# Reordering of the per-step work on the vector and scalar engines, with the degree roots on GPSIMD split per graph slot

A Trainium2 kernel in raw Bass, reviewed for correctness before it was run.

## The reference

~~~python
import numpy as np
import jax
import jax.numpy as jnp
def _softmax(x, axis=-1):
    return jax.nn.softmax(x, axis=axis)
def _gelu(x):
    return jax.nn.gelu(x, approximate=True)
def _silu(x):
    return jax.nn.silu(x)
def _sigmoid(x):
    return jax.nn.sigmoid(x)
def _layernorm(x, axis=-1, eps=1e-05):
    m = jnp.mean(x, axis=axis, keepdims=True)
    v = jnp.var(x, axis=axis, keepdims=True)
    return (x - m) / jnp.sqrt(v + eps)
def _scatter_add(tgt, idx, src, axis=0):
    return tgt.at[idx].add(src)
def _segment_sum(src, seg, n):
    return jax.ops.segment_sum(src, seg, n)
kernel_name = 'mk_adj_resnorm_d4_adj_r2_fe28ea'
def setup_inputs(seed: int=0):
    np.random.seed(seed)
    _w = jnp.asarray
    def _rec_inputs():
        import jax
        import jax.numpy as jnp
        _gk = jax.random.key(seed)
        x = -0.0005207 + 1.001 * jax.random.normal(jax.random.fold_in(_gk, 1), (16, 512, 64), jnp.float32)
        _w = (1.0 + jnp.arange(512, dtype=jnp.float32)) ** (-0.5)
        _w = _w / _w.mean()
        _pij = jnp.clip(0.03125 * _w[:, None] * _w[None, :], 0.0, 1.0)
        _a = jax.random.uniform(jax.random.fold_in(_gk, 2), (16, 512, 512)) < _pij
        _a = jnp.logical_or(_a, jnp.eye(512, dtype=bool))
        _af = _a.astype(jnp.float32)
        _af = _af * jax.random.uniform(jax.random.fold_in(_gk, 3), (16, 512, 512), jnp.float32, 0.05, 1)
        adj = _af
        return (x, adj)
    x, adj = _rec_inputs()
    def _L0_gnn_setup():
        import jax, jax.numpy as jnp
        import numpy as np
        key = jax.random.key(seed)
        k1, k2 = jax.random.split(key)
        B, N, D = (8, 2048, 64)
        x = jax.random.normal(k1, (B, N, D), dtype=jnp.float32)
        A = jax.random.uniform(k2, (B, N, N), dtype=jnp.float32)
        return {'x': x, 'A': A}
    _L0_gnn_all = _L0_gnn_setup()
    _L0_gnn_in = {k: v for k, v in _L0_gnn_all.items() if k in ()}
    del _L0_gnn_all
    def _L1_gnn_setup():
        import jax, jax.numpy as jnp
        import numpy as np
        B, N, F_IN, F_OUT = (32, 1024, 64, 64)
        key = jax.random.key(seed)
        k1, k2, k3 = jax.random.split(key, 3)
        vertices = jax.random.normal(k1, (B, N, F_IN), dtype=jnp.float32)
        g_mat = jax.random.uniform(k2, (B, N, N), dtype=jnp.float32)
        W = jax.random.normal(k3, (F_OUT, F_IN), dtype=jnp.float32) * (1.0 / np.sqrt(F_IN))
        return {'vertices': vertices, 'g_mat': g_mat, 'W': W}
    _L1_gnn_all = _L1_gnn_setup()
    _L1_gnn_in = {k: v for k, v in _L1_gnn_all.items() if k in ('W',)}
    del _L1_gnn_all
    def _L2_gnn_setup():
        import jax, jax.numpy as jnp
        import numpy as np
        K_ORDERS = 4
        def _cheb_forward(inputs, graph, weight, bias):
            B, N, C = inputs.shape
            eye = jnp.eye(N, dtype=graph.dtype)
            d = jnp.sum(graph, axis=-1) ** (-0.5)
            L = eye[None] - d[:, :, None] * graph * d[:, None, :]
            polys = [jnp.broadcast_to(eye, (B, N, N)), L]
            for _ in range(2, K_ORDERS):
                polys.append(2.0 * jnp.matmul(L, polys[-1]) - polys[-2])
            mul_L = jnp.stack(polys[:K_ORDERS], axis=0)
            prop = jnp.einsum('kbnm,bmc->kbnc', mul_L, inputs)
            out = jnp.einsum('kbnc,kcd->bnd', prop, weight[:, 0])
            return out + bias
        key = jax.random.key(seed)
        k1, k2, k3 = jax.random.split(key, 3)
        B, N, C, D = (8, 512, 64, 64)
        inputs = jax.random.normal(k1, (B, N, C), dtype=jnp.float32)
        graph = jax.random.uniform(k2, (B, N, N), dtype=jnp.float32)
        weight = jax.random.normal(k3, (K_ORDERS, 1, C, D), dtype=jnp.float32) * (2.0 / (C + D)) ** 0.5
        bias = jnp.zeros((1, 1, D), dtype=jnp.float32)
        return {'inputs': inputs, 'graph': graph, 'weight': weight, 'bias': bias}
    _L2_gnn_all = _L2_gnn_setup()
    _L2_gnn_in = {k: v for k, v in _L2_gnn_all.items() if k in ('weight', 'bias')}
    del _L2_gnn_all
    def _L3_gnn_setup():
        import jax, jax.numpy as jnp
        import numpy as np
        B, L, F = (8, 2048, 64)
        key = jax.random.key(seed)
        k1, k2, k3, k4 = jax.random.split(key, 4)
        text = jax.random.normal(k1, (B, L, F), dtype=jnp.float32)
        adj = jax.random.uniform(k2, (B, L, L), dtype=jnp.float32)
        weight = jax.random.normal(k3, (F, F), dtype=jnp.float32) * (1.0 / np.sqrt(F))
        bias = jax.random.normal(k4, (F,), dtype=jnp.float32) * 0.01
        return {'text': text, 'adj': adj, 'weight': weight, 'bias': bias}
    _L3_gnn_all = _L3_gnn_setup()
    _L3_gnn_in = {k: v for k, v in _L3_gnn_all.items() if k in ('weight', 'bias')}
    del _L3_gnn_all
    return {'x': x, 'adj': adj, 'L1_gnn_W': _L1_gnn_in['W'], 'L2_gnn_weight': _L2_gnn_in['weight'], 'L2_gnn_bias': _L2_gnn_in['bias'], 'L3_gnn_weight': _L3_gnn_in['weight'], 'L3_gnn_bias': _L3_gnn_in['bias']}
def reference(x, adj, L1_gnn_W, L2_gnn_weight, L2_gnn_bias, L3_gnn_weight, L3_gnn_bias):
    import jax
    import jax.numpy as jnp
    def _L0_gnn_ref(x, A):
        import jax, jax.numpy as jnp
        import numpy as np
        deg = jnp.clip(jnp.sum(A, axis=2, keepdims=True), 1.0, None)
        A_norm = A / deg
        messages = jnp.matmul(A_norm, x)
        return messages
    def _L1_gnn_ref(vertices, g_mat, W):
        import jax, jax.numpy as jnp
        import numpy as np
        B, N, F_IN, F_OUT = (32, 1024, 64, 64)
        agg = jnp.einsum('bnm,bmf->bnf', g_mat, vertices)
        out = jnp.einsum('bnf,of->bno', agg, W)
        return out
    def _L2_gnn_ref(inputs, graph, weight, bias):
        import jax, jax.numpy as jnp
        import numpy as np
        K_ORDERS = 4
        def _cheb_forward(inputs, graph, weight, bias):
            B, N, C = inputs.shape
            eye = jnp.eye(N, dtype=graph.dtype)
            d = jnp.sum(graph, axis=-1) ** (-0.5)
            L = eye[None] - d[:, :, None] * graph * d[:, None, :]
            polys = [jnp.broadcast_to(eye, (B, N, N)), L]
            for _ in range(2, K_ORDERS):
                polys.append(2.0 * jnp.matmul(L, polys[-1]) - polys[-2])
            mul_L = jnp.stack(polys[:K_ORDERS], axis=0)
            prop = jnp.einsum('kbnm,bmc->kbnc', mul_L, inputs)
            out = jnp.einsum('kbnc,kcd->bnd', prop, weight[:, 0])
            return out + bias
        return _cheb_forward(inputs, graph, weight, bias)
    def _L3_gnn_ref(text, adj, weight, bias):
        import jax, jax.numpy as jnp
        import numpy as np
        B, L, F = (8, 2048, 64)
        hidden = jnp.einsum('blf,fo->blo', text, weight)
        out = jnp.einsum('bij,bjo->bio', adj, hidden)
        return out + bias
    x = _layernorm(x + _L0_gnn_ref(x, adj), axis=-1)
    x = _layernorm(x + _L1_gnn_ref(x, adj, L1_gnn_W), axis=-1)
    x = _layernorm(x + _L2_gnn_ref(x, adj, L2_gnn_weight, L2_gnn_bias), axis=-1)
    x = _layernorm(x + _L3_gnn_ref(x, adj, L3_gnn_weight, L3_gnn_bias), axis=-1)
    return x
_drawn_inputs = setup_inputs
def setup_inputs(seed=0):
    import zlib
    import numpy as np
    out = dict(_drawn_inputs(seed))
    spreads = {'L2_gnn_bias': (0.0, 0.1)}
    factors = {'L3_gnn_bias': 8.0}
    for name, (base, spread) in spreads.items():
        noise = np.random.default_rng([zlib.crc32(name.encode()), seed]).standard_normal(out[name].shape)
        drawn = base * np.exp(spread * noise) if base else spread * noise
        out[name] = jnp.asarray(drawn.astype(out[name].dtype))
    for name, factor in factors.items():
        out[name] = (out[name] * factor).astype(out[name].dtype)
    return out
~~~

## The kernel before

This version passed the check below.

~~~python
import concourse.bass as bass
from concourse import mybir
from contextlib import ExitStack
F32 = mybir.dt.float32
F32R = mybir.dt.float32r
BF16 = mybir.dt.bfloat16
ALU = mybir.AluOpType
ACT = mybir.ActivationFunctionType
AX = mybir.AxisListType
SLOTS = 4
EPS = 1e-5
MEAN, LINEAR, CHEB0, XT, CHEB1, CHEB2, CONV = range(7)
STAGES = 7
NORMS = {MEAN: 0, LINEAR: 1, CHEB2: 2, CONV: 3}
OPERANDS = {MEAN: 0, LINEAR: 1, CHEB0: 2, CHEB1: 3, CHEB2: 4, CONV: 5}
FEEDS = {MEAN: LINEAR, LINEAR: CHEB0, CHEB0: CHEB1, CHEB1: CHEB2, CHEB2: CONV}
PARTS = {MEAN: 0, CHEB0: 1, CHEB1: 2, CHEB2: 3}
JOB_STAGES = (MEAN, LINEAR, CHEB0, CHEB1)
def resnorm_kernel(nc, x, adj, w1, w2, b2, w3, b3, out):
    graphs, nodes, feat = x.shape
    P = 128
    tiles = nodes // P
    jobs = SLOTS * tiles
    groups = graphs // SLOTS
    steps = STAGES * SLOTS
    wide = 2 * feat
    assert wide == P and graphs % SLOTS == 0
    a_view = adj.rearrange("b (t p) m -> b p t m", p=P)
    x_view = x.rearrange("b (t p) f -> b p t f", p=P)
    out_view = out.rearrange("b (t p) f -> b p t f", p=P)
    ctx = ExitStack()
    with ctx:
        def sb(name, shape, dt=F32):
            return ctx.enter_context(nc.sbuf_tensor(name, shape, dt))
        def sem(name):
            return ctx.enter_context(nc.semaphore(name))
        a_rows = [sb(f"a_rows{g}", [P, tiles, nodes]) for g in range(SLOTS)]
        at_hi = sb("at_hi", [P, 2, SLOTS, tiles, nodes], F32R)
        at_lo = sb("at_lo", [P, 2, SLOTS, tiles, nodes], F32R)
        centred = [sb(f"centred{g}", [P, tiles, feat]) for g in range(SLOTS)]
        xf = [sb(f"xf{g}", [P, tiles, feat]) for g in range(SLOTS)]
        xb = [sb(f"xb{g}", [P, tiles, feat]) for g in range(SLOTS)]
        x_over_d = [sb(f"x_over_d{g}", [P, tiles, feat]) for g in range(SLOTS)]
        dx = [sb(f"dx{g}", [P, tiles, feat]) for g in range(SLOTS)]
        operand = [sb(f"operand{g}", [P, tiles, wide], F32R) for g in range(SLOTS)]
        y = [sb(f"y{r}", [P, tiles, feat]) for r in range(2)]
        part = sb("part", [P, tiles, feat])
        square = sb("square", [P, tiles, feat])
        pt_sb = [sb(f"pt_sb{r}", [P, nodes]) for r in range(2)]
        summed = sb("summed", [P, nodes], BF16)
        cols = SLOTS * tiles
        rowsum = sb("rowsum", [P, cols])
        clipped = sb("clipped", [P, cols])
        inv_deg = sb("inv_deg", [P, cols])
        inv_sum = sb("inv_sum", [P, cols])
        d = sb("d", [P, cols])
        inv_d = sb("inv_d", [P, cols])
        feat_sum = sb("feat_sum", [P, cols])
        variance = sb("variance", [P, cols])
        var_eps = sb("var_eps", [P, cols])
        rstd = sb("rstd", [P, cols])
        minus_half = sb("minus_half", [P, cols])
        eps = sb("eps", [P, cols])
        ident = sb("ident", [P, P])
        fold_m = {s: sb(f"fold_m{s}", [P, wide]) for s in OPERANDS}
        fold_v0 = sb("fold_v0", [P, wide])
        w1_rows = sb("w1_rows", [feat, wide])
        w2_sb = sb("w2_sb", [P, 4, feat])
        b2_sb = sb("b2_sb", [P, 1, feat])
        b3_sb = sb("b3_sb", [P, 1, feat])
        w_sum = sb("w_sum", [P, 8])
        w_tmp = sb("w_tmp", [P, 2, feat])
        pt = [ctx.enter_context(nc.psum_tensor(f"pt{r}", [P, nodes], F32)) for r in range(2)]
        turned = [ctx.enter_context(nc.psum_tensor(f"turned{r}", [P, nodes], F32)) for r in range(2)]
        folded = [ctx.enter_context(nc.psum_tensor(f"folded{g}", [P, tiles, wide], F32))
                  for g in range(SLOTS)]
        a_loaded = [sem(f"a_loaded{g}") for g in range(SLOTS)]
        x_loaded = [sem(f"x_loaded{g}") for g in range(SLOTS)]
        xf_free = [sem(f"xf_free{g}") for g in range(SLOTS)]
        weights_loaded = sem("weights_loaded")
        turned_done = sem("turned_done")
        product_done = sem("product_done")
        fold_done = sem("fold_done")
        w1_turned = sem("w1_turned")
        at_hi_done = sem("at_hi_done")
        rows_summed = sem("rows_summed")
        pt_copied = sem("pt_copied")
        squared = sem("squared")
        hi_done = sem("hi_done")
        at_lo_done = sem("at_lo_done")
        feat_summed = sem("feat_summed")
        centred_done = sem("centred_done")
        part_done = sem("part_done")
        y_done = sem("y_done")
        cheb_done = sem("cheb_done")
        variance_done = sem("variance_done")
        norm_done = sem("norm_done")
        dx_done = sem("dx_done")
        lo_done = sem("lo_done")
        clip_done = sem("clip_done")
        stats_done = sem("stats_done")
        setup_done = sem("setup_done")
        ident_started = sem("ident_started")
        ident_done = sem("ident_done")
        var_done = sem("var_done")
        rstd_done = sem("rstd_done")
        biased_done = sem("biased_done")
        over_d_done = sem("over_d_done")
        d_done = sem("d_done")
        inv_d_done = sem("inv_d_done")
        def step_count(i, s, g):
            return i * steps + s * SLOTS + g + 1
        def norm_count(i, s, g):
            return i * (len(NORMS) * SLOTS) + NORMS[s] * SLOTS + g + 1
        def operand_count(i, s, g):
            return i * (len(OPERANDS) * SLOTS) + OPERANDS[s] * SLOTS + g + 1
        def part_count(i, s, g):
            return i * (len(PARTS) * SLOTS) + PARTS[s] * SLOTS + g + 1
        def cheb_count(i, s, g):
            return i * (2 * SLOTS) + (s == CHEB1) * SLOTS + g + 1
        def biased_count(i, s, g):
            return i * (2 * SLOTS) + (s == CHEB2) * SLOTS + g + 1
        def slot_count(i, g):
            return i * SLOTS + g + 1
        def job_count(i, job):
            return i * jobs + job + 1
        def cols_of(t, g):
            return t[:, g * tiles:(g + 1) * tiles]
        def by_row(t, g):
            return cols_of(t, g).unsqueeze(2).broadcast_to([P, tiles, feat])
        def stage_slot(n):
            return n // SLOTS, n % SLOTS
        def job_at(n):
            s, g = stage_slot(n)
            if s not in JOB_STAGES:
                return None
            return JOB_STAGES.index(s) * SLOTS + g
        EYE_V = {CHEB0: 0, CHEB1: 1, CHEB2: 2}
        SETUP_STEPS = 25
        block = ctx.enter_context(nc.Block())
        @block.sync
        def _(sp):
            def load_a(p, g):
                sp.dma_start(a_rows[g][:, :, :], a_view[p * SLOTS + g]).then_inc(a_loaded[g], 16)
            def load_x(p, g):
                sp.dma_start(centred[g][:, :, :], x_view[p * SLOTS + g]).then_inc(x_loaded[g], 16)
            def reload_a(p):
                for g in range(SLOTS):
                    sp.wait_ge(turned_done, job_count(p - 1, g * tiles + tiles - 1))
                    sp.wait_ge(rows_summed, job_count(p - 1, g * tiles + tiles - 1))
                    load_a(p, g)
            def reload_x(p):
                for g in range(SLOTS):
                    sp.wait_ge(y_done, norm_count(p - 1, MEAN, g))
                    load_x(p, g)
            def store(i):
                for g in range(SLOTS):
                    sp.wait_ge(norm_done, norm_count(i, CONV, g))
                    sp.dma_start(out_view[i * SLOTS + g], xf[g][:, :, :]).then_inc(xf_free[g], 16)
            for g in range(SLOTS):
                load_a(0, g)
                load_x(0, g)
            reload_a(1)
            with sp.Fori(0, groups - 2) as i:
                reload_x(i + 1)
                reload_a(i + 2)
                store(i)
            reload_x(groups - 1)
            store(groups - 2)
            store(groups - 1)
            for g in range(SLOTS):
                sp.wait_ge(xf_free[g], 16 * groups + 16)
        @block.tensor
        def _(pe):
            def turn(p, job):
                g, c = job // tiles, job % tiles
                if c == 0:
                    pe.wait_ge(a_loaded[g], 16 * p + 16)
                if not (isinstance(p, int) and p == 0 and job < 2):
                    pe.wait_ge(at_lo_done, job_count(p, job) - 2)
                for t in range(tiles):
                    last = nc.tensor.transpose(turned[job % 2][:, t * P:(t + 1) * P],
                                               a_rows[g][:, t, c * P:(c + 1) * P], ident[:, :])
                last.then_inc(turned_done, 1)
            def product(i, s, g):
                r = g % 2
                if s != MEAN or g >= 2:
                    pe.wait_ge(pt_copied, step_count(i, s, g) - 2)
                if s == XT:
                    pe.wait_ge(over_d_done, slot_count(i, g))
                    for u in range(tiles // 2):
                        last = nc.tensor.transpose(pt[r][:, u * P:(u + 1) * P],
                                                   x_over_d[g][:, 2 * u:2 * u + 2, :], ident[:, :])
                    last.then_inc(product_done, 1)
                    return
                if s == MEAN:
                    pe.wait_ge(at_lo_done, job_count(i, g * tiles + tiles - 1))
                pe.wait_ge(lo_done, operand_count(i, s, g))
                for c in range(tiles):
                    for a in (at_hi, at_lo):
                        last = nc.tensor.matmul(pt[r][:, :], operand[g][:, c, :], a[:, i % 2, g, c, :],
                                                start=(c == 0 and a is at_hi),
                                                stop=(c == tiles - 1 and a is at_lo))
                last.then_inc(product_done, 1)
            def fold(i, s, g):
                r = g % 2
                pe.wait_ge(pt_copied, step_count(i, s, g))
                if s == XT:
                    pe.wait_ge(part_done, part_count(i, CHEB0, g))
                    for u in range(tiles // 2):
                        last = nc.tensor.matmul(folded[g][:, 2 * u:2 * u + 2, feat:wide],
                                                pt_sb[r][:, u * P:(u + 1) * P], fold_v0[:, :],
                                                start=False, stop=False, skip_group_check=True)
                    last.then_inc(fold_done, 1)
                    return
                for t in range(tiles):
                    last = nc.tensor.matmul(folded[g][:, t, :], pt_sb[r][:, t * P:(t + 1) * P],
                                            fold_m[s][:, :],
                                            start=(t == 0 and s not in (CHEB1, CHEB2)),
                                            stop=(t == tiles - 1), skip_group_check=True)
                last.then_inc(fold_done, 1)
            pe.wait_ge(ident_done, 1)
            pe.wait_ge(weights_loaded, 16 * 8)
            nc.tensor.transpose(pt[0][:, 0:feat], w1_rows[:, :], ident[0:feat, 0:feat]).then_inc(w1_turned, 1)
            for job in range(jobs):
                turn(0, job)
            pe.wait_ge(setup_done, SETUP_STEPS)
            def group(i, last_group):
                for n in range(steps):
                    s, g = stage_slot(n)
                    product(i, s, g)
                    if job_at(n) is not None and not last_group:
                        turn(i + 1, job_at(n))
                    if n > 0:
                        fold(i, *stage_slot(n - 1))
                fold(i, *stage_slot(steps - 1))
            with pe.Fori(0, groups - 1) as i:
                group(i, False)
            group(groups - 1, True)
        @block.scalar
        def _(act):
            act.dma_start(w1_rows[:, 0:feat], w1).then_inc(weights_loaded, 16)
            act.dma_start(w1_rows[:, feat:wide], w1).then_inc(weights_loaded, 16)
            for half in (0, feat):
                act.dma_start(w2_sb[half:half + feat, :, :],
                              w2.rearrange("k o c d -> c (k o) d")).then_inc(weights_loaded, 16)
                act.dma_start(fold_m[CONV][half:half + feat, 0:feat], w3).then_inc(weights_loaded, 16)
            act.dma_start(b2_sb[:, 0, :], b2[0, 0, :].partition_broadcast(P)).then_inc(weights_loaded, 16)
            act.dma_start(b3_sb[:, 0, :], b3.partition_broadcast(P)).then_inc(weights_loaded, 16)
            def turned_hi(p, job):
                g, c = job // tiles, job % tiles
                act.wait_ge(turned_done, job_count(p, job))
                nc.scalar.activation(at_hi[:, p % 2, g, c, :], turned[job % 2][:, :],
                                     ACT.Copy).then_inc(at_hi_done, 1)
            def sum_rows(p, job):
                g, t = job // tiles, job % tiles
                if t == 0:
                    act.wait_ge(a_loaded[g], 16 * p + 16)
                if g == 0 and t == 0:
                    act.wait_ge(stats_done, p)
                    act.wait_ge(inv_d_done, p)
                if not (isinstance(p, int) and p == 0 and job == 0):
                    act.wait_ge(rows_summed, job_count(p, job) - 1)
                nc.scalar.activation(summed[:, :], a_rows[g][:, t, :], ACT.Copy,
                                     accum_out=rowsum[:, job:job + 1]).then_inc(rows_summed, 1)
            def copy_pt(i, s, g):
                r = g % 2
                act.wait_ge(product_done, step_count(i, s, g))
                if s != MEAN or g >= 2:
                    act.wait_ge(fold_done, step_count(i, s, g) - 2)
                n = nodes if s != XT else tiles // 2 * P
                nc.scalar.activation(pt_sb[r][:, 0:n], pt[r][:, 0:n], ACT.Copy).then_inc(pt_copied, 1)
            def square_y(i, s, g):
                act.wait_ge(y_done, norm_count(i, s, g))
                nc.scalar.activation(square[:, :, :], y[g % 2][:, :, :], ACT.Square,
                                     scale=feat ** -0.5).then_inc(squared, 1)
            def hi_first(p, g):
                act.wait_ge(centred_done, slot_count(p, g))
                if not isinstance(p, int):
                    act.wait_ge(product_done, step_count(p - 1, CONV, g))
                nc.scalar.activation(operand[g][:, :, 0:feat], centred[g][:, :, :],
                                     ACT.Copy).then_inc(hi_done, 1)
            def hi(i, s, g):
                if s == LINEAR:
                    act.wait_ge(dx_done, slot_count(i, g))
                    src = dx[g]
                elif s in (CHEB0, CHEB1):
                    act.wait_ge(cheb_done, cheb_count(i, s, g))
                    src = xf[g]
                else:
                    act.wait_ge(norm_done, norm_count(i, s, g))
                    src = xf[g]
                act.wait_ge(product_done, step_count(i, s, g))
                nc.scalar.activation(operand[g][:, :, 0:feat], src[:, :, :], ACT.Copy).then_inc(hi_done, 1)
            for g in range(SLOTS):
                hi_first(0, g)
            for job in range(jobs):
                turned_hi(0, job)
                sum_rows(0, job)
            def group(i, last_group):
                def incoming(n):
                    copy_pt(i, *stage_slot(n))
                    if job_at(n) is not None and not last_group:
                        turned_hi(i + 1, job_at(n))
                incoming(0)
                incoming(1)
                for n in range(steps):
                    s, g = stage_slot(n)
                    if n > 0:
                        before = stage_slot(n - 1)
                        if before[0] in FEEDS:
                            hi(i, *before)
                    if s in NORMS:
                        square_y(i, s, g)
                    if s == CONV and not last_group:
                        hi_first(i + 1, g)
                    if job_at(n) is not None and not last_group:
                        sum_rows(i + 1, job_at(n))
                    if n + 2 < steps:
                        incoming(n + 2)
            with act.Fori(0, groups - 1) as i:
                group(i, False)
            group(groups - 1, True)
        @block.vector
        def _(dve):
            count = [0]
            def setup(ins):
                count[0] += 1
                ins.then_inc(setup_done, 1)
                dve.wait_ge(setup_done, count[0])
            def sum_feat(p, g):
                dve.wait_ge(x_loaded[g], 16 * p + 16)
                nc.vector.tensor_reduce(cols_of(feat_sum, g), centred[g][:, :, :], AX.X, ALU.add)\
                    .then_inc(feat_summed, 1)
            def centre(p, g):
                dve.wait_ge(feat_summed, slot_count(p, g))
                nc.vector.scalar_tensor_tensor(centred[g][:, :, :], by_row(feat_sum, g), -1.0 / feat,
                                               centred[g][:, :, :], ALU.mult, ALU.add)\
                    .then_inc(centred_done, 1)
            def lo_first(p, g):
                dve.wait_ge(hi_done, operand_count(p, MEAN, g))
                nc.vector.tensor_tensor(operand[g][:, :, feat:wide], centred[g][:, :, :],
                                        operand[g][:, :, 0:feat].bitcast(F32), ALU.subtract)\
                    .then_inc(lo_done, 1)
            def turned_lo(p, job):
                g, c = job // tiles, job % tiles
                dve.wait_ge(at_hi_done, job_count(p, job))
                nc.vector.tensor_tensor(at_lo[:, p % 2, g, c, :], turned[job % 2][:, :],
                                        at_hi[:, p % 2, g, c, :].bitcast(F32), ALU.subtract)\
                    .then_inc(at_lo_done, 1)
            def clip(p):
                dve.wait_ge(rows_summed, job_count(p, jobs - 1))
                nc.vector.tensor_scalar(clipped[:, :], rowsum[:, :], 1.0, None, ALU.max).then_inc(clip_done, 1)
            def invert(p):
                dve.wait_ge(clip_done, p + 1)
                nc.vector.reciprocal(inv_deg[:, :], clipped[:, :])
                nc.vector.reciprocal(inv_sum[:, :], rowsum[:, :]).then_inc(stats_done, 1)
            def read_fold(i, s, g):
                own = folded[g][:, :, 0:feat]
                if (s, g) == (CHEB2, 0):
                    dve.wait_ge(cheb_done, cheb_count(i, CHEB1, SLOTS - 1))
                elif s == CHEB1 or s == CHEB0 and g > 0:
                    dve.wait_ge(cheb_done, cheb_count(i, s, g) - 1)
                elif s in (MEAN, CHEB2) and g > 0:
                    dve.wait_ge(y_done, norm_count(i, s, g) - 1)
                dve.wait_ge(fold_done, step_count(i, s, g))
                if s == MEAN:
                    dve.wait_ge(stats_done, i + 1)
                    nc.vector.tensor_tensor(part[:, :, :], own, by_row(inv_deg, g), ALU.mult)\
                        .then_inc(part_done, 1)
                    residual = centred[g]
                elif s in (CHEB0, CHEB1):
                    factor = -1.0 if s == CHEB0 else -2.0
                    nc.vector.scalar_tensor_tensor(part[:, :, :], own, factor, by_row(inv_sum, g),
                                                   ALU.mult, ALU.mult).then_inc(part_done, 1)
                    dve.wait_ge(part_done, part_count(i, s, g))
                    if s == CHEB0:
                        dve.wait_ge(biased_done, biased_count(i, LINEAR, g))
                        dve.wait_ge(over_d_done, slot_count(i, g))
                    nc.vector.tensor_tensor(xf[g][:, :, :], part[:, :, :], dx[g][:, :, :], ALU.add)\
                        .then_inc(cheb_done, 1)
                    return
                elif s == CHEB2:
                    nc.vector.scalar_tensor_tensor(part[:, :, :], folded[g][:, :, feat:wide], -1.0,
                                                   by_row(d, g), ALU.mult, ALU.mult).then_inc(part_done, 1)
                    residual = xb[g]
                elif s == LINEAR:
                    residual = xf[g]
                else:
                    dve.wait_ge(biased_done, biased_count(i, CHEB2, g))
                    residual = xb[g]
                if s in (MEAN, CHEB2):
                    dve.wait_ge(part_done, part_count(i, s, g))
                    own = part[:, :, :]
                nc.vector.tensor_tensor(y[g % 2][:, :, :], own, residual[:, :, :], ALU.add)\
                    .then_inc(y_done, 1)
            def sum_squares(i, s, g):
                dve.wait_ge(squared, norm_count(i, s, g))
                nc.vector.tensor_reduce(cols_of(variance, g), square[:, :, :], AX.X, ALU.add)\
                    .then_inc(variance_done, 1)
            def normalise(i, s, g):
                dve.wait_ge(rstd_done, norm_count(i, s, g))
                if s == MEAN:
                    dve.wait_ge(xf_free[g], 16 * i + 16)
                nc.vector.tensor_tensor(xf[g][:, :, :], y[g % 2][:, :, :], by_row(rstd, g), ALU.mult)\
                    .then_inc(norm_done, 1)
                if s == LINEAR:
                    dve.wait_ge(norm_done, norm_count(i, s, g))
                    dve.wait_ge(d_done, i + 1)
                    nc.vector.tensor_tensor(dx[g][:, :, :], xf[g][:, :, :], by_row(d, g), ALU.mult)\
                        .then_inc(dx_done, 1)
            def lo(i, s, g):
                dve.wait_ge(hi_done, operand_count(i, FEEDS[s], g))
                src = dx[g] if s == LINEAR else xf[g]
                nc.vector.tensor_tensor(operand[g][:, :, feat:wide], src[:, :, :],
                                        operand[g][:, :, 0:feat].bitcast(F32), ALU.subtract)\
                    .then_inc(lo_done, 1)
            for g in range(SLOTS):
                nc.vector.memset(xf[g][:, 0, 0:1], 0.0).then_inc(xf_free[g], 16)
            setup(nc.vector.memset(minus_half[:, :], -0.5))
            setup(nc.vector.memset(eps[:, :], EPS))
            for s in (MEAN, LINEAR, CONV):
                setup(nc.vector.memset(fold_m[s][:, feat:wide], 0.0))
            setup(nc.vector.memset(fold_v0[:, :], 0.0))
            for g in range(SLOTS):
                sum_feat(0, g)
                centre(0, g)
            for g in range(SLOTS):
                lo_first(0, g)
            dve.wait_ge(ident_done, 1)
            for s in (MEAN, CHEB0, CHEB1, CHEB2):
                setup(nc.vector.tensor_tensor(fold_m[s][:, 0:feat], ident[:, 0:feat], ident[:, feat:wide],
                                              ALU.add))
            dve.wait_ge(weights_loaded, 16 * 8)
            dve.wait_ge(w1_turned, 1)
            w1_t = fold_m[LINEAR][:, 0:feat]
            w3_c = fold_m[CONV][:, 0:feat]
            setup(nc.vector.tensor_copy(w1_t, pt[0][:, 0:feat]))
            nc.vector.tensor_reduce(w_sum[:, 0:4], w2_sb[:, :, :], AX.X, ALU.add)
            nc.vector.tensor_reduce(w_sum[:, 4:5], w1_t, AX.X, ALU.add)
            nc.vector.tensor_reduce(w_sum[:, 5:6], w3_c, AX.X, ALU.add)
            nc.vector.tensor_reduce(w_sum[:, 6:7], b2_sb[:, 0, :], AX.X, ALU.add)
            setup(nc.vector.tensor_reduce(w_sum[:, 7:8], b3_sb[:, 0, :], AX.X, ALU.add))
            setup(nc.vector.scalar_tensor_tensor(w2_sb[:, :, :], w_sum[:, 0:4].unsqueeze(2).broadcast_to([P, 4, feat]),
                                                 -1.0 / feat, w2_sb[:, :, :], ALU.mult, ALU.add))
            for n, w in enumerate((w1_t, w3_c, b2_sb[:, 0, :], b3_sb[:, 0, :])):
                setup(nc.vector.scalar_tensor_tensor(w, w_sum[:, 4 + n:5 + n].broadcast_to([P, feat]),
                                                     -1.0 / feat, w, ALU.mult, ALU.add))
            w_k = [w2_sb[:, k, :] for k in range(4)]
            v1, v2, v3 = (fold_m[s][:, feat:wide] for s in (CHEB0, CHEB1, CHEB2))
            setup(nc.vector.tensor_scalar(v3, w_k[3], 2.0, None, ALU.mult))
            setup(nc.vector.scalar_tensor_tensor(v2, w_k[3], 2.0, w_k[2], ALU.mult, ALU.add))
            setup(nc.vector.tensor_scalar(v2, v2, 2.0, None, ALU.mult))
            setup(nc.vector.scalar_tensor_tensor(w_tmp[:, 0, :], w_k[3], 3.0, w_k[1], ALU.mult, ALU.add))
            setup(nc.vector.scalar_tensor_tensor(v1, w_k[2], 2.0, w_tmp[:, 0, :], ALU.mult, ALU.add))
            setup(nc.vector.tensor_tensor(w_tmp[:, 0, :], w_k[0], w_k[1], ALU.add))
            setup(nc.vector.tensor_tensor(w_tmp[:, 1, :], w_k[2], w_k[3], ALU.add))
            for h in range(2):
                rows = slice(h * feat, (h + 1) * feat)
                ins = nc.vector.scalar_tensor_tensor(fold_v0[rows, rows], w_tmp[rows, 0, :], -1.0,
                                                     w_tmp[rows, 1, :], ALU.mult, ALU.subtract)
            setup(ins)
            assert count[0] == SETUP_STEPS, count[0]
            for job in range(jobs):
                turned_lo(0, job)
            clip(0)
            invert(0)
            def group(i, last_group):
                def split_job(n):
                    if n < steps and job_at(n) is not None and not last_group:
                        turned_lo(i + 1, job_at(n))
                split_job(0)
                for n in range(steps):
                    s, g = stage_slot(n)
                    before = stage_slot(n - 1) if n > 0 else (None, None)
                    if before[0] in NORMS:
                        normalise(i, *before)
                    if s != XT:
                        read_fold(i, s, g)
                    if before[0] in FEEDS:
                        lo(i, *before)
                    if s == CONV and not last_group and g > 0:
                        lo_first(i + 1, g - 1)
                    split_job(n + 1)
                    if s in NORMS:
                        sum_squares(i, s, g)
                    if s == CHEB2 and not last_group:
                        sum_feat(i + 1, g)
                        centre(i + 1, g)
                    if (s, g) == (CONV, 0) and not last_group:
                        clip(i + 1)
                        invert(i + 1)
                normalise(i, CONV, SLOTS - 1)
                if not last_group:
                    lo_first(i + 1, SLOTS - 1)
            with dve.Fori(0, groups - 1) as i:
                group(i, False)
            group(groups - 1, True)
        @block.gpsimd
        def _(pool):
            nc.gpsimd.memset(ident[:, :], 0.0).then_inc(ident_started, 1)
            pool.wait_ge(ident_started, 1)
            nc.gpsimd.affine_select(out=ident[:, :], in_=ident[:, :], compare_op=ALU.not_equal, fill=1.0,
                                    base=0, pattern=[[-1, P]], channel_multiplier=1).then_inc(ident_done, 1)
            def root(p):
                pool.wait_ge(rows_summed, job_count(p, jobs - 1))
                if not isinstance(p, int) or p:
                    pool.wait_ge(part_done, p * (len(PARTS) * SLOTS))
                nc.gpsimd.tensor_tensor(d[:, :], rowsum[:, :], minus_half[:, :], ALU.pow).then_inc(d_done, 1)
                pool.wait_ge(d_done, p + 1)
                nc.gpsimd.tensor_tensor(inv_d[:, :], rowsum[:, :], d[:, :], ALU.mult).then_inc(inv_d_done, 1)
            def root_var(i, s, g):
                pool.wait_ge(variance_done, norm_count(i, s, g))
                nc.gpsimd.tensor_tensor(cols_of(var_eps, g), cols_of(variance, g), cols_of(eps, g),
                                        ALU.add).then_inc(var_done, 1)
                pool.wait_ge(var_done, norm_count(i, s, g))
                nc.gpsimd.tensor_tensor(cols_of(rstd, g), cols_of(var_eps, g), cols_of(minus_half, g),
                                        ALU.pow).then_inc(rstd_done, 1)
            def add_bias(i, s, g):
                bias = b2_sb if s == LINEAR else b3_sb
                pool.wait_ge(norm_done, norm_count(i, s, g))
                nc.gpsimd.tensor_tensor(xb[g][:, :, :], xf[g][:, :, :], bias[:, :, :].broadcast_to([P, tiles, feat]),
                                        ALU.add).then_inc(biased_done, 1)
            def over_d(i, g):
                pool.wait_ge(norm_done, norm_count(i, LINEAR, g))
                pool.wait_ge(inv_d_done, i + 1)
                nc.gpsimd.tensor_tensor(x_over_d[g][:, :, :], xf[g][:, :, :], by_row(inv_d, g), ALU.mult)\
                    .then_inc(over_d_done, 1)
            pool.wait_ge(setup_done, SETUP_STEPS)
            root(0)
            def group(i, last_group):
                for n in range(steps):
                    s, g = stage_slot(n)
                    before = stage_slot(n - 1) if n > 0 else (None, None)
                    if before[0] == LINEAR:
                        over_d(i, before[1])
                        add_bias(i, *before)
                    if before[0] == CHEB2:
                        add_bias(i, *before)
                    if s in NORMS:
                        root_var(i, s, g)
                    if (s, g) == (CONV, 0) and not last_group:
                        root(i + 1)
            with pool.Fori(0, groups - 1) as i:
                group(i, False)
            group(groups - 1, True)
_INS = ['x', 'adj', 'L1_gnn_W', 'L2_gnn_weight', 'L2_gnn_bias', 'L3_gnn_weight', 'L3_gnn_bias']
_OUTS = [((16, 512, 64), 'float32')]
def kernel(**inputs):
    import numpy as _np
    import concourse.bacc as _bacc
    from concourse import mybir as _mybir
    from concourse.bass_utils import run_bass_kernel_spmd as _run
    nc = _bacc.Bacc("TRN2", target_bir_lowering=False, num_devices=1)
    arrays, args = {}, []
    for name in _INS:
        a = _np.ascontiguousarray(inputs[name])
        arrays[f"in_{name}_dram"] = a
        args.append(nc.dram_tensor(f"in_{name}_dram", a.shape, _mybir.dt.from_np(a.dtype), kind="ExternalInput").ap())
    for i, (shape, dtype) in enumerate(_OUTS):
        dt = _mybir.dt.from_np(_np.dtype(dtype))
        args.append(nc.dram_tensor(f"out_{i}_dram", shape, dt, kind="ExternalOutput").ap())
    resnorm_kernel(nc, *args)
    r = _run(nc, [arrays], core_ids=[0])
    got = tuple(r.results[0][f"out_{i}_dram"] for i in range(len(_OUTS)))
    return got[0]
~~~

## The change

The change shortens the chain from a folded product to its normalisation. On the vector engine each step now reads its fold first, then normalises the previous slot, then sums squares; the scalar engine squares `y` before it rounds the previous slot's operand. The degree roots `d` and `inv_d` of the next group are computed one slot at a time during the CONV stage, with `d_done` and `inv_d_done` counted per slot, so no single root of all columns holds up GPSIMD.

~~~diff
--- before.py
+++ after.py
@@ -255,11 +255,11 @@
             def sum_rows(p, job):
                 g, t = job // tiles, job % tiles
                 if t == 0:
                     act.wait_ge(a_loaded[g], 16 * p + 16)
-                if g == 0 and t == 0:
+                if g == 0 and t == 0 and not isinstance(p, int):
                     act.wait_ge(stats_done, p)
-                    act.wait_ge(inv_d_done, p)
+                    act.wait_ge(inv_d_done, p * SLOTS)
                 if not (isinstance(p, int) and p == 0 and job == 0):
                     act.wait_ge(rows_summed, job_count(p, job) - 1)
                 nc.scalar.activation(summed[:, :], a_rows[g][:, t, :], ACT.Copy,
                                      accum_out=rowsum[:, job:job + 1]).then_inc(rows_summed, 1)
@@ -305,14 +305,14 @@
                 incoming(0)
                 incoming(1)
                 for n in range(steps):
                     s, g = stage_slot(n)
+                    if s in NORMS:
+                        square_y(i, s, g)
                     if n > 0:
                         before = stage_slot(n - 1)
                         if before[0] in FEEDS:
                             hi(i, *before)
-                    if s in NORMS:
-                        square_y(i, s, g)
                     if s == CONV and not last_group:
                         hi_first(i + 1, g)
                     if job_at(n) is not None and not last_group:
                         sum_rows(i + 1, job_at(n))
@@ -405,9 +405,9 @@
                 nc.vector.tensor_tensor(xf[g][:, :, :], y[g % 2][:, :, :], by_row(rstd, g), ALU.mult)\
                     .then_inc(norm_done, 1)
                 if s == LINEAR:
                     dve.wait_ge(norm_done, norm_count(i, s, g))
-                    dve.wait_ge(d_done, i + 1)
+                    dve.wait_ge(d_done, slot_count(i, g))
                     nc.vector.tensor_tensor(dx[g][:, :, :], xf[g][:, :, :], by_row(d, g), ALU.mult)\
                         .then_inc(dx_done, 1)
             def lo(i, s, g):
                 dve.wait_ge(hi_done, operand_count(i, FEEDS[s], g))
@@ -472,19 +472,19 @@
                 split_job(0)
                 for n in range(steps):
                     s, g = stage_slot(n)
                     before = stage_slot(n - 1) if n > 0 else (None, None)
+                    if s != XT:
+                        read_fold(i, s, g)
                     if before[0] in NORMS:
                         normalise(i, *before)
-                    if s != XT:
-                        read_fold(i, s, g)
+                    if s in NORMS:
+                        sum_squares(i, s, g)
                     if before[0] in FEEDS:
                         lo(i, *before)
                     if s == CONV and not last_group and g > 0:
                         lo_first(i + 1, g - 1)
                     split_job(n + 1)
-                    if s in NORMS:
-                        sum_squares(i, s, g)
                     if s == CHEB2 and not last_group:
                         sum_feat(i + 1, g)
                         centre(i + 1, g)
                     if (s, g) == (CONV, 0) and not last_group:
@@ -501,15 +501,18 @@
             nc.gpsimd.memset(ident[:, :], 0.0).then_inc(ident_started, 1)
             pool.wait_ge(ident_started, 1)
             nc.gpsimd.affine_select(out=ident[:, :], in_=ident[:, :], compare_op=ALU.not_equal, fill=1.0,
                                     base=0, pattern=[[-1, P]], channel_multiplier=1).then_inc(ident_done, 1)
-            def root(p):
-                pool.wait_ge(rows_summed, job_count(p, jobs - 1))
-                if not isinstance(p, int) or p:
-                    pool.wait_ge(part_done, p * (len(PARTS) * SLOTS))
-                nc.gpsimd.tensor_tensor(d[:, :], rowsum[:, :], minus_half[:, :], ALU.pow).then_inc(d_done, 1)
-                pool.wait_ge(d_done, p + 1)
-                nc.gpsimd.tensor_tensor(inv_d[:, :], rowsum[:, :], d[:, :], ALU.mult).then_inc(inv_d_done, 1)
+            def root(p, g):
+                if g == 0:
+                    pool.wait_ge(rows_summed, job_count(p, jobs - 1))
+                if not isinstance(p, int):
+                    pool.wait_ge(part_done, part_count(p - 1, CHEB2, g))
+                nc.gpsimd.tensor_tensor(cols_of(d, g), cols_of(rowsum, g), cols_of(minus_half, g),
+                                        ALU.pow).then_inc(d_done, 1)
+                pool.wait_ge(d_done, slot_count(p, g))
+                nc.gpsimd.tensor_tensor(cols_of(inv_d, g), cols_of(rowsum, g), cols_of(d, g),
+                                        ALU.mult).then_inc(inv_d_done, 1)
             def root_var(i, s, g):
                 pool.wait_ge(variance_done, norm_count(i, s, g))
                 nc.gpsimd.tensor_tensor(cols_of(var_eps, g), cols_of(variance, g), cols_of(eps, g),
                                         ALU.add).then_inc(var_done, 1)
@@ -522,13 +525,14 @@
                 nc.gpsimd.tensor_tensor(xb[g][:, :, :], xf[g][:, :, :], bias[:, :, :].broadcast_to([P, tiles, feat]),
                                         ALU.add).then_inc(biased_done, 1)
             def over_d(i, g):
                 pool.wait_ge(norm_done, norm_count(i, LINEAR, g))
-                pool.wait_ge(inv_d_done, i + 1)
+                pool.wait_ge(inv_d_done, slot_count(i, g))
                 nc.gpsimd.tensor_tensor(x_over_d[g][:, :, :], xf[g][:, :, :], by_row(inv_d, g), ALU.mult)\
                     .then_inc(over_d_done, 1)
             pool.wait_ge(setup_done, SETUP_STEPS)
-            root(0)
+            for g in range(SLOTS):
+                root(0, g)
             def group(i, last_group):
                 for n in range(steps):
                     s, g = stage_slot(n)
                     before = stage_slot(n - 1) if n > 0 else (None, None)
@@ -538,10 +542,10 @@
                     if before[0] == CHEB2:
                         add_bias(i, *before)
                     if s in NORMS:
                         root_var(i, s, g)
-                    if (s, g) == (CONV, 0) and not last_group:
-                        root(i + 1)
+                    if s == CONV and not last_group:
+                        root(i + 1, g)
             with pool.Fori(0, groups - 1) as i:
                 group(i, False)
             group(groups - 1, True)
 _INS = ['x', 'adj', 'L1_gnn_W', 'L2_gnn_weight', 'L2_gnn_bias', 'L3_gnn_weight', 'L3_gnn_bias']
~~~

## The check

The check is the build for the chip, then a run in the instruction-level simulator with its race detector on. The run must end, and the outputs must be finite and agree with the reference within bounds. The ways it can end:

A. it passes
B. a data race: two accesses to the same memory (SBUF, PSUM or DRAM) that nothing orders, a PSUM bank conflict among them
C. a semaphore race: a wait that different increments can meet, or an increment or clear that is not ordered with a wait and can change what the wait sees
D. deadlock or hang: instructions wait on each other for ever, whether the build finds the cycle, the simulator stops, or the run times out
E. NaN or inf turns up in an output or on the way
F. wrong values: finite, but they differ from the reference by more than the check allows
G. a read of memory that was never written or still holds another tile's data, or an access out of bounds
H. the build refuses the kernel: no space, an operand or instruction that the hardware rules do not allow, or a check of the builder such as low-precision accumulation
I. the chip stops the program with an error

## The review, before the run

Numbers used: SLOTS 4, tiles 4, groups 4, 28 steps per group. Step n is a (stage, slot) pair.

**Counts of the split root.** `root(p, g)` increments `d_done` and `inv_d_done` once each, so slot g of group p reaches 4p+g+1, which is `slot_count(p, g)`. The waits in `normalise` and `over_d` match. `sum_rows` for p = i+1 waits `inv_d_done >= 4(i+1)` and `stats_done >= i+1`, so every read of the old `rowsum` has finished. For p = 0 there is nothing to wait for.

**WAR on `d` and `inv_d`.** `part_count(p - 1, CHEB2, g)` is the last read of that slot's `d`. `over_d` is covered through `over_d_done`, which `read_fold` waits for at CHEB0. Safe.

**Deadlock.**
- `read_fold(n)` needs `fold(n)`, which follows `product(n+1)` on PE. That product needs at latest the `lo` of step n-3, issued in DVE step n-2.
- `copy_pt(n)` runs in ACT step n-2.
- ACT's `square_y(n)` before `hi(n-1)` matches DVE's `sum_squares(n)` before `lo(n-1)`.
- GPSIMD's `add_bias` and `over_d` for n-1 wait for `normalise(n-1)`, which needs only `root_var(n-1)` from the GPSIMD step before.
- `lo_first`, `turned_lo` and the group boundary keep their order. No cycle found.

**`square`.** `square_y(n)` overwrites what `sum_squares(n-1)` read. It waits for `y_done(n)`, incremented by a DVE instruction after that reduction. In-order completion covers this, and the old code already relies on it (`inv_deg` is covered by the `stats_done` of the next reciprocal).

**`part`.** Explicit `cheb_done` and `y_done` minus-one waits still order each overwrite after the previous read. The boundaries from MEAN to CHEB0 and from CHEB2 to the next group's MEAN are covered by intervening `normalise` waits, the other two by `cheb_done` waits.

**`folded`, `pt`, `turned`.** PE rewrites a bank only after `lo_done`, `part_done`, `pt_copied` or `at_lo_done` from the reader. Unchanged, and no bank conflict found.

**`y`, two buffers: least trust.** `read_fold(n)` writes `y[g % 2]`, which `normalise(n-2)` reads in DVE step n-1.

In the old order, `normalise(n-1)` ran before `read_fold(n)` and waited for `rstd_done(n-1)`. Through `variance_done` that proved all earlier DVE work finished, including `normalise(n-2)`. The new order moves `read_fold(n)` ahead of that wait.

For MEAN, LINEAR and CHEB2 another wait survives: `lo(n-2)` waits for `hi_done`, and `hi` waits for `norm_done` or `dx_done`. CONV is not in `FEEDS`, so it has no such `lo`. The DVE sequence is:

- (CONV,1): write `y[1]`; `normalise(CONV,0)` reads `y[0]`; `sum_squares(CONV,1)`; `lo_first(i+1,0)`.
- (CONV,2): write `y[0]`.

`sum_squares(CONV,1)` waits for `squared`, hence for `y_done(CONV,1)`, which comes before `normalise(CONV,0)`. `lo_first` waits for `hi_first`, hence for `centred_done` and `product_done`. `read_fold(CONV,2)` waits for `fold_done` and `biased_done(CHEB2,2)`, both from older work. None of these requires `norm_done(CONV,0)`.

The same gap exists for `y[1]` between `normalise(CONV,1)` and `read_fold(CONV,3)`. It occurs in every group. MEAN of the next group is covered by `normalise(CONV,3)` and by the `part_done` wait.

Both accesses are on one in-order engine, so values should come out right in practice. The question is whether the detector accepts program order alone. The kernel suggests it does not: `dve.wait_ge(cheb_done, cheb_count(i, s, g) - 1)` has only a same-engine WAR on `part` to guard, and ACT waits for `rows_summed` minus one merely to rewrite the scratch tile `summed`. The Trainium skill's "VectorE: DVE Perf Modes" also says the drain between vector instructions is not a visibility fence, though its measured cases are read-after-write.

**Numerics, reads, build.** The arithmetic is unchanged, each `d` column is written before use, and no allocation or operand form is new.

Chances: A 33, B 58, C 2, D 3, E 1, F 1, G 1, H 1, I 0.

Forecast: B

## The result

The version failed with a data race.

~~~text
RaceCondition: Single-core race (core 0)
WRITE(y0) without proper synchronization with prior op READ(y0) which is DVE instruction #180, but this WRITE is only synchronized with DVE instructions through #179.
Prior Instruction I-3014 : DVE TensorTensor wait:S[rstd_done]>=R[DVE_tmp_2903] out=[dt.float32@xf0_set:[[256, 128], [1, 256]]] in=[dt.float32@y0_set:[[256, 128], [1, 256]], dt.float32@rstd_set:[[16, 128], [1, 4], [0, 64]]] op=AluOpType.mult  update:S[norm_done]++1
Current Instruction I-3027 : DVE TensorTensor wait:S[biased_done]>=R[DVE_tmp_2881] out=[dt.float32@y0_set:[[256, 128], [1, 256]]] in=[dt.float32@folded2_set:[[512, 128], [128, 4], [1, 64]], dt.float32@xb2_set:[[256, 128], [1, 256]]] op=AluOpType.add  update:S[y_done]++1
~~~

## Why

**The fault.** Two lines changed places in the vector engine's `group`: `read_fold(i, s, g)` now comes before `normalise(i, *before)`. `read_fold` writes `y[g % 2]` in a NORMS stage. In CONV that buffer was last read by the `normalise` of the slot two steps back.

**The two instructions.** The prior one reads `y0` and `rstd` and writes `xf0`, so it is `normalise` for slot 0. The current one reads `folded2` and `xb2`, writes `y0` and waits on `biased_done`. Only the `else` branch of `read_fold` does that, so it is `read_fold(i, CONV, 2)`.

**The count fits.** The DVE block issues 65 engine instructions before the loop, waits not counted. In the first trip 114 more come before `normalise(CONV, 0)`:

- 38 in `read_fold`
- 16 in `normalise`
- 13 in `sum_squares`
- 20 in `lo`
- 16 in `turned_lo`
- 8 in `sum_feat` and `centre`
- 3 in `clip` and `invert`

So `read_fold(CONV, 1)` is #179 and `normalise(CONV, 0)` is #180, in trip 0. These are the message's numbers.

**Why only through #179.**

- #181, `sum_squares(CONV, 1)`, waits for `squared`. ACT's `square_y` waited for `y_done(CONV, 1)`, which is #179's increment.
- #182, `lo_first(i + 1, 0)`, waits for `hi_done`. `hi_first` waits for `centred_done` and `product_done`, and both rest only on DVE work older than #180.
- #183, the write, waits for `fold_done` of CONV, slot 2, and `biased_done` of CHEB2, slot 2. Neither depends on #180.

The increment of #180 itself, `norm_done`, is never waited for on a path to #183.

**Why the earlier version passed.** There `normalise(CONV, 1)` preceded `read_fold(CONV, 2)`. Its wait for `rstd_done` goes through GPSIMD to `variance_done(CONV, 1)`. The increment behind that comes from a reduction issued after `normalise(CONV, 0)`, so the read was proved complete.

**Why only CONV.** In MEAN, LINEAR and CHEB2, `lo` follows `normalise` in the same step. It waits for `hi_done`, and ACT's `hi` waited for `norm_done` or, in LINEAR, `dx_done`. CONV is not in `FEEDS`, so that order is missing. By the same reading, `y[1]` between `normalise(CONV, 1)` and `read_fold(CONV, 3)` is open too. The run stopped before showing it.

**Smallest repair, not run.** Add `dve.wait_ge(norm_done, norm_count(i, s, g) - 2)` to the CONV branch of `read_fold`. For slots 2 and 3 this names CONV slots 0 and 1. For slots 0 and 1 it names CHEB2 slots 2 and 3, already complete. The waited increments come earlier in DVE program order, so the wait adds no cycle. It is a real completion wait on the reader, so it cures the ordering and does not merely silence the check. Restoring the old order of the two calls should also remove the report, but gives up part of the change's purpose.

**Not involved.** The per-slot `root`, its `d_done` and `inv_d_done` counts, ACT's earlier `square_y` and the place of `sum_squares` relative to `lo` play no part in this report. Whether they pass the rest of the check is not settled, because the run ended here.

## On a chip

Harm on a chip is unlikely but not excluded by anything measured. The Trainium skill's "VectorE: DVE Perf Modes" says the drain between vector instructions is no data-visibility fence, but its stale cases are reads after writes and one intervening DVE op removes them. Here a write follows a read on the same in-order engine with two instructions between, and no chip run of this kernel is shown.

## The review in hindsight

The review was right and named the exact pair. The deciding step was to ask, stage by stage, which wait still proved `normalise(n-2)` finished once `read_fold(n)` moved ahead of the `rstd_done` wait, and to see that "CONV is not in `FEEDS`, so it has no such `lo`". Its list of waits ("None of these requires `norm_done(CONV,0)`") is the chain behind the message's #179 and #180.

The remaining doubt was whether the detector accepts program order on one engine. The review inferred from the kernel's own same-engine waits, such as the `cheb_done` minus-one wait for `part`, that it does not, and the run agrees. No real flaw shows; since the review found the gap in every group, trip 0 was the first place for a report.

## What to carry to other kernels

When two calls on one engine are swapped, list the buffers that the earlier-moved call writes and find, for each, the wait that proves the last reader complete; it may have been a wait inside the call it now precedes. Do this for every stage separately, because a stage that skips an optional step, as CONV skips `lo`, can lose the only remaining order. In this run the race detector did not take program order on the vector engine as ordering between a read and a later write, so for a buffer that rotates between vector instructions look for an explicit drain between the two, or a wait, direct or through other engines, that reaches the increment of the reader or of a later vector compute instruction. A buffer read by a DMA is another case: a later DMA's increment does not always show that an earlier one has finished.
